# A change to a kernel

A Trainium2 kernel in raw Bass for eight cores. Each change is traced through the code before it is run; then its result is given, and at the end why.

## The inputs

From the reference program:

~~~python
kernel_name = 'mk_macaron_d1_jaxref_1024_85dbb9'
def setup_inputs(seed: int = 0):
    np.random.seed(seed)
    _w = jnp.asarray
    def _L0_attn_setup():
        import jax, jax.numpy as jnp
        import numpy as np
        key = jax.random.key(seed)
        kx, kt = jax.random.split(key)
        b, n, d = (4, 4096, 1024)
        x = jax.random.normal(kx, (b, n, d), dtype=jnp.float32)
        t = jax.random.normal(kt, (n, d), dtype=jnp.float32)
        return {'x': x, 't': t}
    _L0_attn_in = _L0_attn_setup()
    def _L0_ffn_setup():
        import jax, jax.numpy as jnp
        import numpy as np
        DIM = 1024
        HIDDEN = 3072
        SCALE = 1.0 / 127.0
        def _dequant(w_int, dtype):
            return w_int.astype(dtype) * jnp.asarray(SCALE, dtype)
        key = jax.random.key(seed)
        k_x, k_g, k_u, k_d = jax.random.split(key, 4)
        x = jax.random.normal(k_x, (4, 2048, DIM), dtype=jnp.float32)
        w_gate = jax.random.randint(k_g, (HIDDEN, DIM), -127, 128, dtype=jnp.int32)
        w_up = jax.random.randint(k_u, (HIDDEN, DIM), -127, 128, dtype=jnp.int32)
        w_down = jax.random.randint(k_d, (DIM, HIDDEN), -127, 128, dtype=jnp.int32)
        return {'x': x, 'w_gate': w_gate, 'w_up': w_up, 'w_down': w_down}
    _L0_ffn_in = _L0_ffn_setup()
    _d = {
        "L0_attn_x": _L0_attn_in["x"],
        "L0_attn_t": _L0_attn_in["t"],
        "L0_ffn_w_gate": _L0_ffn_in["w_gate"],
        "L0_ffn_w_up": _L0_ffn_in["w_up"],
        "L0_ffn_w_down": _L0_ffn_in["w_down"],
    }
    _x0 = _d["L0_attn_x"]
    _d["L0_attn_x"] = jax.random.normal(jax.random.fold_in(jax.random.key(seed), 1), (8, 8192, 1024), dtype=_x0.dtype)
    del _x0
    return _d
~~~

## The kernel

This version passes the check below. Parts that the changes do not touch are left out, as marked.

~~~python
import contextlib
import math
import numpy as np
import ml_dtypes
import concourse.bass as bass
import concourse.mybir as mybir
from concourse.bass_utils import run_bass_kernel_spmd
F32 = mybir.dt.float32
BF16 = mybir.dt.bfloat16
I32 = mybir.dt.int32
AF = mybir.ActivationFunctionType
ALU = mybir.AluOpType
SEQ, DIM, HID, KLEN = 8192, 1024, 3072, 4096
P = 128
SCALE = float(np.float32(1.0 / 127.0))
EPS = 1e-5
MAGIC = 0x5F3759DF
NTILE = SEQ // P
NBLK = NTILE // 4
NCH = DIM // P
NHT = HID // P
# ... lines 22 to 28 stand in the diff
def _host_constants():
    p = np.arange(P)
    n1p = 2 * (p & 63) + (p >> 6)
    s = np.arange(NS)
# ... lines 33 to 38 stand in the diff
    a = 2 * np.pi * np.outer(n, n) / P
    c_w = np.concatenate([np.cos(a), np.sin(a)], axis=1)
    th = 2 * np.pi * (s[:, None, None] + 0.5) * (n[None, :, None] + 128 * np.arange(64)[None, None, :]) / NFFT
# ... lines 42 to 48 stand in the diff
    def up(self, ins):
        ins.then_inc(self.sem, 1)
        self.n += 1
class Kernel:
    def __init__(self):
# ... lines 54 to 60 stand in the diff
        self.out_h = d("out", [NTILE, P, DIM], F32, kind="ExternalOutput").ap()
        self.s_w = {k: d("s_w" + k, [P, NHT * DIM], BF16, kind="Internal").ap() for k in "gud"}
        self.s_that = d("s_that", [NGRP, P, 2 * NS * P], BF16, kind="Internal").ap()
        self.s_x1 = d("s_x1", [NGRP, P, 64, P], BF16, kind="Internal").ap()
        self.s_win = d("s_win", [NGRP, P, 64, P], BF16, kind="Internal").ap()
        self.s_x2 = d("s_x2", [NTILE, P, DIM], BF16, kind="Internal").ap()
        self.place()
    def at(self, name, cols, dtype, off):
        size = cols * (2 if dtype == BF16 else 4)
        assert off % 64 == 0 and off >= 17408 and off + size <= 229368, (name, off, size)
        return self.nc.alloc_sbuf_tensor_at(name, [P, cols], dtype, offset=off).ap()
    def place(self):
        self.w = {"g": self.at("wg_sb", NHT * DIM, BF16, 17408),
                  "u": self.at("wu_sb", NHT * DIM, BF16, 66560),
                  "d": self.at("wd_sb", NHT * DIM, BF16, 115712)}
        self.hid = self.at("hid", NHT * 512, BF16, 164864)
        self.xb = [self.at("xb0", 4 * DIM, BF16, 203776), self.at("xb1", 4 * DIM, BF16, 189440)]
        self.lnout = [self.at(f"lnout{i}", DIM, BF16, 197632 + 2048 * i) for i in range(3)]
        self.res = [self.at(f"res{i}", 512, F32, 197632 + 2048 * i) for i in range(3)]
        self.ln = self.at("ln", 4 * DIM, BF16, 211968)
        self.xnT = self.at("xnT", NCH * 512, BF16, 220160)
        self.bst = [self.at("bst0", 4 * 12, F32, 228352), self.at("bst1", 4 * 12, F32, 228544)]
        self.mv = [self.at("mv0", 8, F32, 228736), self.at("mv1", 8, F32, 228800)]
# ... lines 84 to 100 stand in the diff
        self.wi = self.at("wi_sb", 2 * P, BF16, 226496)
    def build(self):
        nc = self.nc
        with contextlib.ExitStack() as st:
            self.pair = [st.enter_context(nc.psum_tensor(f"pair{i}", [P, 1024], F32)) for i in range(4)]
            self.pb = [self.pair[i // 2][:, (i % 2) * 512:(i % 2 + 1) * 512] for i in range(8)]
# ... lines 107 to 117 stand in the diff
            self.fs = {}
# ... lines 119 to 132 stand in the diff
                block.vector(self.vector_program)
                block.scalar(self.scalar_program)
                block.gpsimd(self.gpsimd_program)
                block.sync(self.sync_program)
        return nc
    def gpsimd_program(self, g):
# ... lines 139 to 154 stand in the diff
        for i in range(2, NBLK):
            g.wait_ge(s["x1_out"], 64 * (i - 1))
            g.wait_ge(s["l2"], 4 * (i - 1))
            self.load_x(g, i)
        for grp in range(NGRP):
            if grp == 0:
                g.wait_ge(s["x1_out"], 64 * NBLK)
                g.wait_ge(s["down"], 8 * NBLK)
# ... lines 163 to 167 left out
            for q in range(4):
                g.wait_ge(self.c_x2, I2E * grp + 4 * (q + 1))
                g.dma_start(out=self.s_x2.rearrange("j p d -> p j d")[:, 16 * q:16 * q + 16, grp * P:(grp + 1) * P],
                            in_=self.x1[:, 16 * q * P:16 * (q + 1) * P].rearrange("p (j c) -> p j c", j=16)
                            ).then_inc(self.x2_out[q], 16)
    def load_x(self, g, i):
        g.dma_start(out=self.xb[i % 2].rearrange("p (j c) -> p j c", j=4),
                    in_=self.xw[4 * i:4 * i + 4, :, :].rearrange("j p c -> p j c")
                    ).then_inc(self.fs["f1"]["x_in%d" % (i % 2)], 16)
    def cast_weight(self, g, k, q):
        n = NHT * DIM // WCH
# ... lines 179 to 194 stand in the diff
        s = self.fs["f3"]
        for slot in range(3):
            sy.wait_ge(s["o%d" % slot], 16 * ((8 * NBLK - slot + 2) // 3))
    def transposes(self, sy, tag, i):
        s = self.fs[tag]
        xt = self.xnT.rearrange("p (c s) -> p c s", c=NCH)
        if i:
            sy.wait_ge(s["up"], NHT * i)
        for k in range(4):
            sy.wait_ge(s["ln"], 4 * i + k + 1)
            sy.dma_start_transpose(xt[:, :, k * P:(k + 1) * P], self.ln[:, k * DIM:(k + 1) * DIM]
                                   ).then_inc(s["tr"], 16)
    def ffn_sync(self, sy, tag):
        s = self.fs[tag]
        f1 = tag == "f1"
        if not f1:
            sy.wait_ge(self.c_i2, I2E * NGRP)
            self.load_x2(sy, 0)
            self.transposes(sy, tag, 0)
            n = NHT * DIM // WCH
            for q in range(WCH):
                if q == 3:
                    for piece in range(4):
                        sy.wait_ge(self.x2_out[piece], 16 * NGRP)
# ... lines 219 to 221 left out
        for i in range(NBLK):
            if f1 and i:
                self.store_ln2(sy, i - 1)
            if f1 and i == 1:
                n = NHT * DIM // WCH
                for k in "gud":
                    for q in range(WCH):
                        sy.wait_ge(self.w_in[k][q], 16)
                        sy.dma_start(out=self.s_w[k][:, q * n:(q + 1) * n], in_=self.w[k][:, q * n:(q + 1) * n]
                                     ).then_inc(self.w_dump, 16)
            if i + 1 < NBLK:
                self.transposes(sy, tag, i + 1)
            if f1 and i == NBLK - 1:
                sy.wait_ge(s["up"], NHT * NBLK)
# ... lines 236 to 246 stand in the diff
                if not f1:
                    sy.wait_ge(s["ev"], m + 1)
                    sy.dma_start(out=self.out_h[4 * i + k // 2, :, (k % 2) * 512:(k % 2 + 1) * 512],
# ... lines 250 to 257 stand in the diff
                     in_=self.s_x2[4 * i:4 * i + 4, :, :].rearrange("j p d -> p j d")).then_inc(self.fs["f3"]["x_in%d" % (i % 2)], 16)
    def store_ln2(self, sy, i):
        s = self.fs["f1"]
        for k in range(4):
            m = 4 * i + k
            sy.wait_ge(s["l2"], m + 1)
            sy.dma_start(out=self.s_win.rearrange("g p j c -> p j g c")[:, m, :, :],
# ... lines 265 to 289 stand in the diff
        n = NHT * DIM // WCH
        sy.wait_ge(self.c_s2, S2E * NGRP)
# ... lines 292 to 352 stand in the diff
        w_in = self.w_in if f1 else self.w_back
        wg = self.w["g"].rearrange("p (h c q) -> p h c q", h=NHT, c=NCH)
        wu = self.w["u"].rearrange("p (h c q) -> p h c q", h=NHT, c=NCH)
        wd = self.w["d"].rearrange("p (h d) -> p h d", h=NHT)
        xt = self.xnT.rearrange("p (c s) -> p c s", c=NCH)
# ... lines 358 to 370 stand in the diff
            for ht in range(NHT):
                n = i * NHT + ht
                q = ht % 2
                if i == 0 and ht % 6 == 0:
                    t.wait_ge(w_in["g"][ht // 6], 16)
                if n >= 2:
                    t.wait_ge(s["silu"], n - 1)
                for c in range(NCH):
                    ins = t.matmul(pg[q][:, :], wg[:, ht, c, :], xt[:, c, :], start=(c == 0), stop=(c == NCH - 1))
                ins.then_inc(s["gate"], 1)
# ... lines 381 to 384 left out
                for c in range(NCH):
                    ins = t.matmul(pu[q][:, :], wu[:, ht, c, :], xt[:, c, :], start=(c == 0), stop=(c == NCH - 1))
                ins.then_inc(s["up"], 1)
            for k in range(8):
                m = 8 * i + k
                tt, dh = k // 2, k % 2
                if m >= 4:
                    t.wait_ge(s["ev"], m - 3)
                for hc in range(NHT):
                    if i == 0 and k == 0 and hc % 6 == 0:
                        t.wait_ge(w_in["d"][hc // 6], 16)
                    if k == 0 and hc == NHT - 2:
                        t.wait_ge(s["hid"], NHT * (i + 1))
# ... lines 398 to 451 stand in the diff
            pb = self.pb[4 + e % 4]
            if e >= 4:
                t.wait_ge(self.c_x2, I2E * grp + e - 3)
            for jq in range(4):
                for l in (0, 1):
                    n1 = 2 * (4 * e + jq) + l
                    ins = t.matmul(pb[64 * l:64 * l + 64, jq * P:(jq + 1) * P], hv[:, n1, :], zv[0:NR, n1, :],
                                   start=True, stop=True, tile_position=(0, 64 * l))
            ins.then_inc(self.c_i2, 1)
# ... lines 461 to 479 stand in the diff
        for grp in range(NGRP):
# ... lines 481 to 500 stand in the diff
        b = self.bst[which][:, 12 * k:12 * k + 12]
        st.up(v.bn_stats(b[:, 0:6], x[:, k * DIM:k * DIM + 512]))
# ... lines 503 to 513 stand in the diff
        st.up(v.tensor_scalar(y.bitcast(I32), y.bitcast(I32), -1, MAGIC, ALU.mult, ALU.add))
        for _ in range(3):
            v.wait_ge(self.vs, st.n)
            st.up(v.tensor_mul(tmp, y, y))
            v.wait_ge(self.vs, st.n)
            st.up(v.scalar_tensor_tensor(tmp, tmp, -0.5, vv, ALU.mult, ALU.mult))
            v.wait_ge(self.vs, st.n)
            st.up(v.scalar_tensor_tensor(y, tmp, 1.5, y, ALU.add, ALU.mult))
        v.wait_ge(self.vs, st.n)
    def apply(self, v, out, x, which, k):
        return v.tensor_scalar(out, x[:, k * DIM:(k + 1) * DIM], self.mv[which][:, 2 * k:2 * k + 1],
                               self.rs[which][:, k:k + 1], ALU.subtract, ALU.mult)
    def first_norm(self, v, tag, st):
        s = self.fs[tag]
# ... lines 528 to 530 left out
        self.rsqrt(v, st, 0)
        for k in range(4):
            self.apply(v, self.ln[:, k * DIM:(k + 1) * DIM], self.xb[0], 0, k).then_inc(s["ln"], 1)
    def ffn_vector(self, v, tag, st):
        s = self.fs[tag]
        f1 = tag == "f1"
        def ln2(i, k):
            m = 4 * i + k
            if m >= 3:
                v.wait_ge(s["o%d" % (m % 3)], 16 * (m // 3))
            self.apply(v, self.lnout[m % 3][:, :], self.xb[i % 2], 1, k).then_inc(s["l2"], 1)
        for i in range(NBLK):
            xn = self.xb[(i + 1) % 2]
            for ht in range(NHT):
# ... lines 545 to 547 left out
                v.wait_ge(s["up"], n + 1)
                v.tensor_mul(h, h, self.pb[2 + ht % 2][:, :]).then_inc(s["hid"], 1)
                if f1 and i and ht == 0:
                    self.rsqrt(v, st, 1)
                if f1 and i and 1 <= ht <= 4:
                    ln2(i - 1, ht - 1)
                if i + 1 < NBLK:
# ... lines 555 to 558 left out
                    if ht == 18:
                        self.rsqrt(v, st, 0)
                        v.wait_ge(s["tr"], 64 * (i + 1))
                    if 19 <= ht <= 22:
                        k = ht - 19
                        self.apply(v, self.ln[:, k * DIM:(k + 1) * DIM], xn, 0, k).then_inc(s["ln"], 1)
            x = self.xb[i % 2]
            for k in range(8):
                m = 8 * i + k
                xh = x[:, k * 512:(k + 1) * 512]
                v.wait_ge(s["down"], m + 1)
                if f1:
                    v.scalar_tensor_tensor(xh, self.pb[4 + k % 4][:, :], 0.5 * SCALE * SCALE, xh,
                                           ALU.mult, ALU.add).then_inc(s["ev"], 1)
# ... lines 573 to 641 stand in the diff
            s.wait_ge(self.x2_out[q], 16 * NGRP)
        self.ffn_scalar(s, "f3")
    def ffn_scalar(self, sc, tag):
        s = self.fs[tag]
        for n in range(NBLK * NHT):
            ht = n % NHT
# ... lines 648 to 670 stand in the diff
    if "nc" not in _NC:
        _NC["nc"] = Kernel().build()
# ... lines 673 to 683 stand in the diff
    base.update(_host_constants())
    in_maps = []
    for c in range(8):
        m = dict(base)
        m["xw"] = np.ascontiguousarray(tokens(x[c].astype(np.float32), 64).reshape(NTILE, P, DIM))
        in_maps.append(m)
    res = run_bass_kernel_spmd(_NC["nc"], in_maps, core_ids=list(range(8)))
    outs = []
    for c in range(8):
        o = res.results[c]["out"].reshape(64, 2, 64, DIM)
        outs.append(o.transpose(2, 0, 1, 3).reshape(SEQ, DIM))
    return np.stack(outs, axis=0).astype(np.float32)
~~~

## The check

Each version is built for the chip and then run in the instruction-level simulator with its race detector on. The run must end, and the outputs must be finite and agree with the reference within bounds. A version can fail by a data race, a semaphore race, a deadlock, NaN or inf, wrong values, a read of memory that it has not written, or a refusal by the build. The simulator fills memory that was never written with NaN and refuses most reads of bytes that still belong to an earlier tile. The race detector takes semaphore waits and drains, with what follows from them, as order. Queue order serves between TensorE's matmuls and transposes, except in the row-tile case below; on another engine it does not order a compute instruction's write after an earlier compute instruction's read, whatever the distance. It also counts as data races, when nothing orders them, two engines on one PSUM bank and 32-partition quadrant, reads included; two matmuls from different row tiles of one tiling mode into one bank and quadrant; and two Pool instructions in which different Q7 cores both read or both write the same 16 partitions, the cores being counted from each operand's start partition. A wait on an engine's compute instruction covers its earlier compute instructions. Most reads of SBUF or PSUM bytes last written under another tensor's name are refused, padding included.

## Change 1, to the kernel above

~~~diff
--- before.py
+++ after.py
@@ -22,7 +22,9 @@
 NGRP = NCH
 NFFT, NS, NR = 12288, 48, 96
 S1E = P // 8
-S2E = NS // 4
+S2E = 12
+NCK = 4
+CKW = 32 * 2 * NS
 I1E = P // 8
 I2E = 16
 WCH = 4
@@ -33,6 +35,7 @@
     n = np.arange(P)
     ang = 2 * np.pi * np.outer(p & 63, s + 0.5) / NR
     c_f = np.concatenate([np.cos(ang), -np.sin(ang)], axis=1)
+    c_t = c_f[64 * (p >> 6) + (p & 31)]
     g = np.exp(-2j * np.pi * (n1p[:, None, None] * (s[None, :, None] + 0.5) / NFFT
                               + n1p[:, None, None] * n[None, None, :] / P))
     c_g = np.stack([g.real, g.imag], axis=2)
@@ -42,7 +45,7 @@
     c_h = np.zeros((P, P, 64))
     c_h[0:NS], c_h[NS:NR] = (2.0 / NFFT) * np.cos(th), (-2.0 / NFFT) * np.sin(th)
     return {k: np.ascontiguousarray(v.reshape(P, -1)).astype(ml_dtypes.bfloat16)
-            for k, v in (("c_f", c_f), ("c_g", c_g), ("c_w", c_w), ("c_h", c_h))}
+            for k, v in (("c_f", c_f), ("c_t", c_t), ("c_g", c_g), ("c_w", c_w), ("c_h", c_h))}
 class Step:
     def __init__(self, sem):
         self.sem, self.n = sem, 0
@@ -54,7 +57,7 @@
         nc = self.nc = bass.Bass("TRN2", target_bir_lowering=False)
         d = nc.dram_tensor
         self.xw = d("xw", [NTILE, P, DIM], F32, kind="ExternalInput").ap()
-        self.tw = d("tw", [NGRP, 2, 32, 64 * P], F32, kind="ExternalInput").ap()
+        self.tw = d("tw", [NGRP, P, 64 * 64], F32, kind="ExternalInput").ap()
         self.w_h = {k: d("w" + k, [P, NHT * DIM], I32, kind="ExternalInput").ap() for k in "gud"}
         self.c_in = {k: d(k, list(v.shape), BF16, kind="ExternalInput").ap()
                      for k, v in _host_constants().items()}
@@ -84,17 +87,17 @@
         self.rs = [self.at("rs0", 4, F32, 228864), self.at("rs1", 4, F32, 228928)]
         self.var = [self.at("var0", 4, F32, 228992), self.at("var1", 4, F32, 229056)]
         self.tmp = [self.at("tmp0", 4, F32, 229120), self.at("tmp1", 4, F32, 229184)]
-        self.tg = self.at("tg_sb", NS * 2 * P, BF16, 115712)
-        self.tf = self.at("tf_sb", NR, BF16, 140288)
-        self.twin = self.at("twin", 64 * P, BF16, 140480)
-        self.tB = self.at("tB", P * 3 * NS, BF16, 156864)
-        self.tX = [self.at(f"tX{i}", 2048, BF16, 193792 + 4096 * i) for i in (0, 1)]
+        self.tg = self.at("tg_sb", NS * 2 * P, BF16, 103424)
+        self.tf = self.at("tf_sb", NR, BF16, 128000)
+        self.twin = self.at("twin", 64 * 64, BF16, 128192)
+        self.tB = self.at("tB", P * 3 * NS, BF16, 136384)
+        self.tX = self.at("tX", P * 2 * NS, BF16, 173248)
         self.g = self.at("g_sb", NS * 2 * P, BF16, 17408)
         self.f = self.at("f_sb", NR, BF16, 41984)
         self.B = self.at("B", P * 3 * NS, BF16, 42176)
         self.win = self.at("win", 64 * P, BF16, 79040)
-        self.T = [self.at(f"T{i}", 2048, BF16, 95424 + 4096 * i) for i in range(3)]
-        self.pq = [self.at("pq0", 2048, BF16, 115904), self.at("pq1", 2048, BF16, 120000)]
+        self.T = [self.at(f"T{i}", CKW, BF16, 95424 + 2 * CKW * i) for i in range(3)]
+        self.q = self.at("q", CKW, BF16, 113856)
         self.Z = self.at("Z", P * P, BF16, 124096)
         self.x1 = self.at("x1", 64 * P, BF16, 156864)
         self.yh = self.at("yh", 3 * NS * P + 64 * P, BF16, 173248)
@@ -107,11 +110,11 @@
             def sem(name):
                 return st.enter_context(nc.semaphore(name))
             self.vs = sem("vec_step")
-            self.tc_in, self.t_in = sem("tc_in"), sem("t_in")
+            self.tc_in, self.tg_in, self.t_in = sem("tc_in"), sem("tg_in"), sem("t_in")
             self.t_s1, self.t_s1v, self.t_s1s = sem("t_s1"), sem("t_s1v"), sem("t_s1s")
             self.t_neg, self.c_neg = sem("t_neg"), sem("c_neg")
             self.t_s2, self.t_s2v, self.t_s2s = sem("t_s2"), sem("t_s2v"), sem("t_s2s")
-            self.th_out = [sem("th_out0"), sem("th_out1")]
+            self.th_out = sem("th_out")
             self.w_in = {k: [sem(f"w{k}_in{q}") for q in range(WCH)] for k in "gud"}
             self.w_back = {k: [sem(f"w{k}_back{q}") for q in range(WCH)] for k in "gud"}
             self.w_dump = sem("w_dump")
@@ -119,14 +122,14 @@
             for t in ("f1", "f3"):
                 self.fs[t] = {k: sem(t + k) for k in (
                     "x_in0", "x_in1", "ln", "tr", "gate", "up", "silu", "hid", "down", "ev",
-                    "o0", "o1", "o2", "x1_out", "l2")}
+                    "o0", "o1", "o2", "x1_out", "l2", "last")}
             self.c_cst, self.c_hw = sem("c_cst"), sem("c_hw")
             self.win_in, self.x1_in = sem("win_in"), sem("x1_in")
             self.x2_out = [sem(f"x2_out{q}") for q in range(4)]
             self.th_in = [sem(f"th_in{i}") for i in range(3)]
-            self.c_s1, self.c_b = sem("c_s1"), sem("c_b")
+            self.c_s1, self.c_bs, self.c_bv = sem("c_s1"), sem("c_bs"), sem("c_bv")
             self.c_s2, self.c_x, self.c_mul = sem("c_s2"), sem("c_x"), sem("c_mul")
-            self.c_i1, self.c_zv, self.c_zs = sem("c_i1"), sem("c_zv"), sem("c_zs")
+            self.c_i1, self.c_z = sem("c_i1"), sem("c_z")
             self.c_i2, self.c_x2 = sem("c_i2"), sem("c_x2")
             with nc.Block() as block:
                 block.tensor(self.tensor_program)
@@ -139,16 +142,16 @@
         s = self.fs["f1"]
         for grp in range(NGRP):
             if grp:
-                g.wait_ge(self.t_s1, S1E * grp)
-            for l in (0, 1):
-                g.dma_start(out=self.twin[64 * l:64 * l + 32, :], in_=self.tw[grp, l, :, :]).then_inc(self.t_in, 16)
+                g.wait_ge(self.t_s1, 8 * grp)
+            g.dma_start(out=self.twin[:, :], in_=self.tw[grp, :, :]).then_inc(self.t_in, 16)
             if grp == 0:
                 self.load_x(g, 0)
             if grp < WCH:
                 self.cast_weight(g, "g", grp)
-                self.cast_weight(g, "u", grp)
-        for half in (0, 1):
-            g.wait_ge(self.th_out[half], 16 * 3 * NGRP)
+                if grp < WCH - 1:
+                    self.cast_weight(g, "u", grp)
+        g.wait_ge(self.th_out, 16 * NGRP)
+        self.cast_weight(g, "u", WCH - 1)
         self.load_x(g, 1)
         for q in range(WCH):
             self.cast_weight(g, "d", q)
@@ -179,16 +182,14 @@
         g.dma_start(out=self.w[k][:, q * n:(q + 1) * n], in_=self.w_h[k][:, q * n:(q + 1) * n]
                     ).then_inc(self.w_in[k][q], 16)
     def sync_program(self, sy):
-        sy.dma_start(out=self.tg[:, :], in_=self.c_in["c_g"][:, :]).then_inc(self.tc_in, 16)
-        sy.dma_start(out=self.tf[:, :], in_=self.c_in["c_f"][:, :]).then_inc(self.tc_in, 16)
-        for grp in range(NGRP):
-            for ck in range(6):
-                sy.wait_ge(self.t_s2v, 6 * grp + ck + 1)
-                sy.wait_ge(self.t_s2s, 6 * grp + ck + 1)
-                sy.dma_start(out=self.s_that[grp, :, ck * 2048:(ck + 1) * 2048], in_=self.tX[ck % 2][:, :]
-                             ).then_inc(self.th_out[ck % 2], 16)
-            if grp == 0:
+        sy.dma_start(out=self.tf[:, :], in_=self.c_in["c_t"][:, :]).then_inc(self.tc_in, 16)
+        sy.dma_start(out=self.tg[:, :], in_=self.c_in["c_g"][:, :]).then_inc(self.tg_in, 16)
+        for grp in range(NGRP):
+            if grp == 1:
                 self.transposes(sy, "f1", 0)
+            sy.wait_ge(self.t_s2v, S2E // 2 * (grp + 1))
+            sy.wait_ge(self.t_s2s, S2E // 2 * (grp + 1))
+            sy.dma_start(out=self.s_that[grp, :, :], in_=self.tX[:, :]).then_inc(self.th_out, 16)
         self.ffn_sync(sy, "f1")
         self.conv_sync(sy)
         self.ffn_sync(sy, "f3")
@@ -236,11 +237,20 @@
                 sy.wait_ge(self.w_dump, 16 * 3 * WCH)
                 sy.dma_start(out=self.g[:, :], in_=self.c_in["c_g"][:, :]).then_inc(self.c_cst, 16)
                 sy.dma_start(out=self.f[:, :], in_=self.c_in["c_f"][:, :]).then_inc(self.c_cst, 16)
+                for slot in range(3):
+                    sy.wait_ge(s["o%d" % slot], 16 * ((4 * (NBLK - 1) - slot + 2) // 3))
+                sy.dma_start(out=self.win[:, 0:60 * P], in_=self.s_win[0, :, 0:60, :].rearrange("p j c -> p (j c)")
+                             ).then_inc(self.win_in, 16)
             for k in range(8):
                 m = 8 * i + k
                 if f1 and k % 2 == 1:
                     j = 4 * i + k // 2
                     sy.wait_ge(s["ev"], m + 1)
+                    if i == NBLK - 1:
+                        sy.wait_ge(s["l2"], j + 1)
+                        sy.dma_start(out=self.s_win.rearrange("g p j c -> p j g c")[:, j, :, :],
+                                     in_=self.ln[:, (k // 2) * DIM:(k // 2 + 1) * DIM].rearrange(
+                                         "p (g c) -> p g c", g=NGRP)).then_inc(s["last"], 16)
                     sy.dma_start(out=self.s_x1.rearrange("g p j c -> p j g c")[:, j, :, :],
                                  in_=self.xb[i % 2][:, (k // 2) * DIM:(k // 2 + 1) * DIM].rearrange(
                                      "p (g c) -> p g c", g=NGRP)).then_inc(s["x1_out"], 16)
@@ -250,8 +260,6 @@
                                  in_=self.res[m % 3][:, :]).then_inc(s["o%d" % (m % 3)], 16)
             if not f1 and i + 2 < NBLK:
                 self.load_x2(sy, i + 2)
-        if f1:
-            self.store_ln2(sy, NBLK - 1)
     def load_x2(self, sy, i):
         sy.wait_ge(self.x2_out[i // 4], 16 * NGRP)
         sy.dma_start(out=self.xb[i % 2].rearrange("p (j d) -> p j d", j=4),
@@ -265,25 +273,23 @@
                          in_=self.lnout[m % 3].rearrange("p (g c) -> p g c", g=NGRP)).then_inc(s["o%d" % (m % 3)], 16)
     def conv_sync(self, sy):
         s = self.fs["f1"]
-        for slot in range(3):
-            sy.wait_ge(s["o%d" % slot], 16 * ((4 * NBLK - slot + 2) // 3))
-        self.load_win(sy, 0)
+        sy.wait_ge(s["last"], 64)
+        sy.dma_start(out=self.win[:, 60 * P:], in_=self.s_win[0, :, 60:64, :].rearrange("p j c -> p (j c)")
+                     ).then_inc(self.win_in, 16)
         sy.wait_ge(s["down"], 8 * NBLK)
         sy.wait_ge(s["tr"], 64 * NBLK)
-        for ck in range(3):
-            self.load_that(sy, 0, ck)
+        for n in range(3):
+            self.load_that(sy, n)
         sy.dma_start(out=self.yh[:, 3 * NS * P:], in_=self.c_in["c_h"][:, :]).then_inc(self.c_hw, 16)
         sy.dma_start(out=self.wi[:, :], in_=self.c_in["c_w"][:, :]).then_inc(self.c_hw, 16)
         sy.wait_ge(self.c_s1, S1E)
         self.load_win(sy, 1)
         for grp in range(NGRP):
-            for ck in range(3, 6):
-                sy.wait_ge(self.c_mul, 6 * grp + ck - 2)
-                self.load_that(sy, grp, ck)
-            if grp + 1 < NGRP:
-                for ck in range(3):
-                    sy.wait_ge(self.c_mul, 6 * grp + ck + 4)
-                    self.load_that(sy, grp + 1, ck)
+            for ck in range(NCK):
+                n = NCK * grp + ck
+                if n + 3 < NCK * NGRP:
+                    sy.wait_ge(self.c_mul, n + 1)
+                    self.load_that(sy, n + 3)
             if grp + 2 < NGRP:
                 sy.wait_ge(self.c_s1, S1E * (grp + 2))
                 self.load_win(sy, grp + 2)
@@ -292,61 +298,68 @@
         for q in range(WCH):
             sy.dma_start(out=self.w["g"][:, q * n:(q + 1) * n], in_=self.s_w["g"][:, q * n:(q + 1) * n]
                          ).then_inc(self.w_back["g"][q], 16)
-        sy.wait_ge(self.c_mul, 6 * NGRP)
+        sy.wait_ge(self.c_mul, NCK * NGRP)
         for q in range(WCH):
             sy.dma_start(out=self.w["u"][:, q * n:(q + 1) * n], in_=self.s_w["u"][:, q * n:(q + 1) * n]
                          ).then_inc(self.w_back["u"][q], 16)
     def load_win(self, sy, grp):
         sy.dma_start(out=self.win[:, :], in_=self.s_win[grp, :, :, :].rearrange("p j c -> p (j c)")
                      ).then_inc(self.win_in, 16)
-    def load_that(self, sy, grp, ck):
-        sy.dma_start(out=self.T[ck % 3][:, :], in_=self.s_that[grp, :, ck * 2048:(ck + 1) * 2048]
-                     ).then_inc(self.th_in[ck % 3], 16)
+    def load_that(self, sy, n):
+        grp, ck = n // NCK, n % NCK
+        sy.dma_start(out=self.T[n % 3][:, :], in_=self.s_that[grp, :, ck * CKW:(ck + 1) * CKW]
+                     ).then_inc(self.th_in[n % 3], 16)
     def tensor_program(self, t):
-        t.wait_ge(self.tc_in, 32)
+        t.wait_ge(self.tc_in, 16)
         for grp in range(NGRP):
             self.t_group_tensor(t, grp)
         self.ffn_tensor(t, "f1")
         t.wait_ge(self.c_cst, 32)
-        self.s1_tensor(t, 0)
+        for e in range(S1E):
+            self.s1_unit(t, 0, e)
         t.wait_ge(self.c_hw, 32)
         for grp in range(NGRP):
             self.s2_tensor(t, grp)
-            if grp + 1 < NGRP:
-                self.s1_tensor(t, grp + 1)
-            self.inverse_tensor(t, grp)
+            for e in range(I1E):
+                self.i1_unit(t, grp, e)
+                if grp + 1 < NGRP:
+                    self.s1_unit(t, grp + 1, e)
+            self.i2_tensor(t, grp)
         self.ffn_tensor(t, "f3")
     def t_group_tensor(self, t, grp):
         winv = self.twin.rearrange("p (j c) -> p j c", j=64)
         Bv = self.tB.rearrange("p (a k c) -> p a k c", a=3, c=P)
         gv = self.tg.rearrange("p (s a q) -> p s a q", s=NS, a=2)
-        t.wait_ge(self.t_in, 32 * (grp + 1))
-        for e in range(S1E):
-            pb = self.pair[2 + e % 2]
-            u = S1E * grp + e
+        t.wait_ge(self.t_in, 16 * (grp + 1))
+        for u in range(8):
+            half = [self.pair[2 * (u % 2)], self.pair[2 * (u % 2) + 1]]
             if u >= 2:
-                t.wait_ge(self.t_s1s if e % 2 == 0 else self.t_s1v, (u - 2) // 2 + 1)
-            for c in range(8 * e, 8 * e + 8):
-                o = (c % 8 // 4) * 512 + c % 4 * NR
-                for l in (0, 1):
-                    ins = t.matmul(pb[64 * l:64 * l + 64, o:o + NR], winv[64 * l:64 * l + 32, :, c],
-                                   self.tf[64 * l:64 * l + 32, :], start=True, stop=True,
-                                   tile_position=(64 * l, 64 * l))
+                t.wait_ge(self.t_s1s, 8 * grp + u - 1)
+                t.wait_ge(self.t_s1v, 8 * grp + u - 1)
+            elif grp:
+                t.wait_ge(self.t_s2s, S2E // 2 * (grp - 1) + 5 + u)
+                t.wait_ge(self.t_s2v, S2E // 2 * (grp - 1) + 5 + u)
+            for c in range(8):
+                o = (c // 4) * 512 + c % 4 * NR
+                for h in (0, 1):
+                    for l in (0, 1):
+                        r = 64 * l + 32 * h
+                        ins = t.matmul(half[h][64 * l:64 * l + 64, o:o + NR], winv[r:r + 32, :, 8 * u + c],
+                                       self.tf[r:r + 32, :], start=True, stop=True, tile_position=(r, 64 * l))
             ins.then_inc(self.t_s1, 1)
+        if grp == 0:
+            t.wait_ge(self.tg_in, 16)
         for e in range(S2E):
-            u = S2E * grp + e
             if e in (0, 3):
                 t.wait_ge(self.t_neg, 2 * grp + (1 if e == 0 else 2))
-            if u >= 2:
-                t.wait_ge(self.t_s2s if e % 2 == 0 else self.t_s2v, (u - 2) // 2 + 1)
-            self.s2_matmuls(t, self.pair[e % 2], gv, Bv, e).then_inc(self.t_s2, 1)
-    def s2_matmuls(self, t, pb, gv, Bv, e):
-        for sq in range(4):
-            k = 4 * e + sq
-            o = pb[:, 256 * sq:256 * sq + 256]
-            t.matmul(o, gv[:, k, 0, :], Bv[:, 1:3, k, :], start=True, stop=False)
-            ins = t.matmul(o, gv[:, k, 1, :], Bv[:, 0:2, k, :], start=False, stop=True)
-        return ins
+            if e >= 4:
+                t.wait_ge(self.t_s2s if e % 2 == 0 else self.t_s2v, S2E // 2 * grp + (e - 4) // 2 + 1)
+            for sq in range(4):
+                k = 4 * e + sq
+                o = self.pair[e % 4][:, 256 * sq:256 * sq + 256]
+                t.matmul(o, gv[:, k, 0, :], Bv[:, 1:3, k, :], start=True, stop=False)
+                ins = t.matmul(o, gv[:, k, 1, :], Bv[:, 0:2, k, :], start=False, stop=True)
+            ins.then_inc(self.t_s2, 1)
     def ffn_tensor(self, t, tag):
         s = self.fs[tag]
         f1 = tag == "f1"
@@ -358,13 +371,10 @@
         hid = self.hid.rearrange("p (h s) -> p h s", h=NHT)
         pg, pu, pd = self.pb[0:2], self.pb[2:4], self.pb[4:8]
         if f1:
-            t.wait_ge(self.t_s1s, S1E // 2 * NGRP)
-            t.wait_ge(self.t_s1v, S1E // 2 * NGRP)
             t.wait_ge(self.t_s2s, S2E // 2 * NGRP)
             t.wait_ge(self.t_s2v, S2E // 2 * NGRP)
         else:
-            t.wait_ge(self.c_zs, 12 * NGRP)
-            t.wait_ge(self.c_zv, 4 * NGRP)
+            t.wait_ge(self.c_z, I1E * NGRP)
             t.wait_ge(self.c_x2, I2E * NGRP)
         for i in range(NBLK):
             t.wait_ge(s["tr"], 64 * (i + 1))
@@ -398,54 +408,65 @@
                     ins = t.matmul(pd[k % 4][:, :], hid[:, hc, tt * P:(tt + 1) * P],
                                    wd[:, hc, dh * 512:(dh + 1) * 512], start=(hc == 0), stop=(hc == NHT - 1))
                 ins.then_inc(s["down"], 1)
-    def s1_tensor(self, t, grp):
+    def s1_unit(self, t, grp, e):
         winv = self.win.rearrange("p (j c) -> p j c", j=64)
-        t.wait_ge(self.win_in, 16 * (grp + 1))
-        if grp == 0:
-            t.wait_ge(self.fs["f1"]["ev"], 8 * NBLK)
-        if grp >= 2:
-            t.wait_ge(self.c_x2, I2E * (grp - 1))
-        for e in range(S1E):
-            pb = self.pair[2 + e % 2]
-            if e >= 2:
-                t.wait_ge(self.c_b, S1E * grp + e - 1)
-            for c in range(8 * e, 8 * e + 8):
-                o = (c % 8 // 4) * 512 + c % 4 * NR
-                for l in (0, 1):
-                    ins = t.matmul(pb[64 * l:64 * l + 64, o:o + NR], winv[64 * l:64 * l + 64, :, c],
-                                   self.f[64 * l:64 * l + 64, :], start=True, stop=True,
-                                   tile_position=(64 * l, 64 * l))
-            ins.then_inc(self.c_s1, 1)
+        if e == 0:
+            t.wait_ge(self.win_in, 16 * (grp + 2))
+            if grp == 0:
+                t.wait_ge(self.fs["f1"]["ev"], 8 * NBLK)
+            else:
+                t.wait_ge(self.c_x2, I2E * (grp - 1))
+        pb = self.pair[2 + e % 2]
+        if e >= 2:
+            self.wait_b(t, grp, e - 2)
+        for c in range(8 * e, 8 * e + 8):
+            o = (c % 8 // 4) * 512 + c % 4 * NR
+            for l in (0, 1):
+                ins = t.matmul(pb[64 * l:64 * l + 64, o:o + NR], winv[64 * l:64 * l + 64, :, c],
+                               self.f[64 * l:64 * l + 64, :], start=True, stop=True,
+                               tile_position=(64 * l, 64 * l))
+        ins.then_inc(self.c_s1, 1)
+    def wait_b(self, eng, grp, e):
+        if e < 10:
+            eng.wait_ge(self.c_bs, 10 * grp + e + 1)
+        else:
+            eng.wait_ge(self.c_bv, 6 * grp + e - 9)
     def s2_tensor(self, t, grp):
         Bv = self.B.rearrange("p (a k c) -> p a k c", a=3, c=P)
         gv = self.g.rearrange("p (s a q) -> p s a q", s=NS, a=2)
         for e in range(S2E):
-            if e in (0, 3):
+            if e in (0, 1):
                 t.wait_ge(self.c_neg, 2 * grp + (1 if e == 0 else 2))
             if e >= 2:
                 t.wait_ge(self.c_x, S2E * grp + e - 1)
-            self.s2_matmuls(t, self.pair[e % 2], gv, Bv, e).then_inc(self.c_s2, 1)
-    def inverse_tensor(self, t, grp):
+            c0 = 64 * (e // 6)
+            for sq in range(8):
+                k = 8 * (e % 6) + sq
+                o = self.pair[e % 2][:, 128 * sq:128 * sq + 128]
+                t.matmul(o, gv[:, k, 0, :], Bv[:, 1:3, k, c0:c0 + 64], start=True, stop=False)
+                ins = t.matmul(o, gv[:, k, 1, :], Bv[:, 0:2, k, c0:c0 + 64], start=False, stop=True)
+            ins.then_inc(self.c_s2, 1)
+    def i1_unit(self, t, grp, e):
+        pb = self.pair[e % 2]
+        if e % 4 == 0:
+            t.wait_ge(self.c_mul, NCK * grp + e // 4 + 1)
+        if e < 2:
+            t.wait_ge(self.c_x, S2E * (grp + 1))
+        else:
+            t.wait_ge(self.c_z, I1E * grp + e - 1)
+        for cq in range(8):
+            a = 3 * NS * (8 * e + cq)
+            o = pb[:, cq * P:(cq + 1) * P]
+            t.matmul(o, self.yh[:, a + NS:a + NS + P], self.wi[:, 0:P], start=True, stop=False)
+            ins = t.matmul(o, self.yh[:, a:a + P], self.wi[:, P:2 * P], start=False, stop=True)
+        ins.then_inc(self.c_i1, 1)
+    def i2_tensor(self, t, grp):
         hv = self.yh[0:NR, 3 * NS * P:].rearrange("p (n q) -> p n q", n=P)
         zv = self.Z.rearrange("p (n c) -> p n c", c=P)
-        t.wait_ge(self.c_mul, 6 * (grp + 1))
-        for e in range(I1E):
-            pb = self.pair[e % 2]
-            if e >= 2:
-                if (e - 2) % 4 == 3:
-                    t.wait_ge(self.c_zv, 4 * grp + (e - 1) // 4)
-                else:
-                    t.wait_ge(self.c_zs, 12 * grp + (e - 1) - (e - 1) // 4)
-            for cq in range(8):
-                c = 8 * e + cq
-                o = pb[:, cq * P:(cq + 1) * P]
-                t.matmul(o, self.yh[:, 3 * NS * c + NS:3 * NS * c + NS + P], self.wi[:, 0:P], start=True, stop=False)
-                ins = t.matmul(o, self.yh[:, 3 * NS * c:3 * NS * c + P], self.wi[:, P:2 * P], start=False, stop=True)
-            ins.then_inc(self.c_i1, 1)
-        t.wait_ge(self.c_zs, 12 * (grp + 1))
-        t.wait_ge(self.c_zv, 4 * (grp + 1))
+        t.wait_ge(self.c_z, I1E * (grp + 1))
         if grp + 1 < NGRP:
-            t.wait_ge(self.c_b, S1E * (grp + 2))
+            self.wait_b(t, grp + 1, S1E - 2)
+            self.wait_b(t, grp + 1, S1E - 1)
         else:
             t.wait_ge(self.c_x2, I2E * grp)
         for e in range(I2E):
@@ -461,19 +482,17 @@
     def vector_program(self, v):
         st = Step(self.vs)
         for grp in range(NGRP):
-            for e in range(1, S1E, 2):
-                v.wait_ge(self.t_s1, S1E * grp + e + 1)
-                self.s1_copy(v.tensor_copy, self.tB, e).then_inc(self.t_s1v, 1)
-            v.wait_ge(self.t_s1v, S1E // 2 * (grp + 1))
-            v.wait_ge(self.t_s1s, S1E // 2 * (grp + 1))
+            for u in range(8):
+                v.wait_ge(self.t_s1, 8 * grp + u + 1)
+                self.s1_copy(v.tensor_copy, self.tB, 8 + u, self.pair[2 * (u % 2) + 1]).then_inc(self.t_s1v, 1)
+            v.wait_ge(self.t_s1v, 8 * (grp + 1))
+            v.wait_ge(self.t_s1s, 8 * (grp + 1))
             self.negate(v, self.tB, self.t_neg)
+            if grp:
+                v.wait_ge(self.th_out, 16 * grp)
             for e in range(1, S2E, 2):
-                ck = e // 2
-                u = 3 * grp + ck // 2
                 v.wait_ge(self.t_s2, S2E * grp + e + 1)
-                if u:
-                    v.wait_ge(self.th_out[ck % 2], 16 * u)
-                self.s2_copy(v.tensor_copy, self.tx_slots(e), e).then_inc(self.t_s2v, 1)
+                self.tx_copy(v.tensor_copy, e).then_inc(self.t_s2v, 1)
             if grp == 0:
                 self.first_norm(v, "f1", st)
         self.ffn_vector(v, "f1", st)
@@ -481,20 +500,18 @@
             self.conv_vector(v, grp, st)
         self.first_norm(v, "f3", st)
         self.ffn_vector(v, "f3", st)
-    def s1_copy(self, copy, B, e):
+    def s1_copy(self, copy, B, e, pb):
         return copy(B[:, NS * P:].rearrange("p (k b c) -> p k b c", k=NR, c=4)[:, :, 2 * e:2 * e + 2, :],
-                    self.pair[2 + e % 2].rearrange("p (b w) -> p b w", b=2)[:, :, 0:4 * NR].rearrange(
-                        "p b (c k) -> p k b c", c=4))
+                    pb.rearrange("p (b w) -> p b w", b=2)[:, :, 0:4 * NR].rearrange("p b (c k) -> p k b c", c=4))
     def negate(self, v, B, sem):
         for a, b in ((0, 12 * P), (12 * P, NS * P)):
             v.tensor_scalar(B[:, a:b], B[:, 2 * NS * P + a:2 * NS * P + b], -1.0, None, ALU.mult).then_inc(sem, 1)
     def i1_copy(self, copy, e):
         return copy(self.Z[0:NR, :].rearrange("p (n c) -> p n c", c=P)[:, :, 8 * e:8 * e + 8],
                     self.pair[e % 2][0:NR, :].rearrange("p (c n) -> p n c", c=8))
-    def s2_copy(self, copy, out, e):
-        return copy(out, self.pair[e % 2].rearrange("p (s r c) -> p c r s", s=4, r=2))
-    def tx_slots(self, e):
-        return self.tX[e // 2 % 2].rearrange("p (c r s) -> p c r s", c=P, r=2)[:, :, :, 4 * (e % 2):4 * (e % 2) + 4]
+    def tx_copy(self, copy, e):
+        tv = self.tX.rearrange("p (c r s) -> p c r s", c=P, r=2)
+        return copy(tv[:, :, :, 4 * e:4 * e + 4], self.pair[e % 4].rearrange("p (s r c) -> p c r s", s=4, r=2))
     def planes(self):
         return self.yh[:, 0:3 * NS * P].rearrange("p (c a s) -> p c a s", c=P, a=3)
     def tile_stats(self, v, st, x, which, k):
@@ -503,11 +520,11 @@
         st.up(v.bn_stats(b[:, 6:12], x[:, k * DIM + 512:(k + 1) * DIM]))
         v.wait_ge(self.vs, st.n)
         st.up(v.bn_aggr(self.mv[which][:, 2 * k:2 * k + 2], b))
-    def rsqrt(self, v, st, which):
-        mv = self.mv[which].rearrange("p (k two) -> p k two", two=2)
-        vv, y, tmp = self.var[which], self.rs[which], self.tmp[which]
+    def rsqrt(self, v, st, which, k0=0, k1=4):
+        mv = self.mv[which].rearrange("p (k two) -> p k two", two=2)[:, k0:k1, :]
+        vv, y, tmp = (t[:, k0:k1] for t in (self.var[which], self.rs[which], self.tmp[which]))
         v.wait_ge(self.vs, st.n)
-        st.up(v.tensor_scalar(vv[:, :], mv[:, :, 1], 1.0, EPS, ALU.mult, ALU.add))
+        st.up(v.tensor_scalar(vv, mv[:, :, 1], 1.0, EPS, ALU.mult, ALU.add))
         v.wait_ge(self.vs, st.n)
         st.up(v.tensor_single_scalar(y.bitcast(I32), vv.bitcast(I32), 1, ALU.logical_shift_right))
         v.wait_ge(self.vs, st.n)
@@ -573,69 +590,70 @@
                     if k % 2 == 1:
                         v.wait_ge(s["ev"], m + 1)
                         self.tile_stats(v, st, x, 1, k // 2)
+                        if i == NBLK - 1:
+                            tt = k // 2
+                            self.rsqrt(v, st, 1, tt, tt + 1)
+                            self.apply(v, self.ln[:, tt * DIM:(tt + 1) * DIM], x, 1, tt).then_inc(s["l2"], 1)
                 else:
                     if m >= 3:
                         v.wait_ge(s["o%d" % (m % 3)], 16 * (m // 3))
                     v.scalar_tensor_tensor(self.res[m % 3][:, :], self.pb[4 + k % 4][:, :], 0.5 * SCALE * SCALE, xh,
                                            ALU.mult, ALU.add).then_inc(s["ev"], 1)
-        if f1:
-            self.rsqrt(v, st, 1)
-            for k in range(4):
-                ln2(NBLK - 1, k)
     def conv_vector(self, v, grp, st):
+        yv = self.planes()
+        Q = self.q.rearrange("p (c r s) -> p c r s", c=32, r=2)
         if grp == 0:
             v.wait_ge(self.fs["f1"]["x1_out"], 64 * NBLK)
             v.wait_ge(self.fs["f1"]["down"], 8 * NBLK)
-            for slot in range(3):
-                v.wait_ge(self.fs["f1"]["o%d" % slot], 16 * ((4 * NBLK - slot + 2) // 3))
-            v.wait_ge(self.c_b, S1E)
-            self.negate(v, self.B, self.c_neg)
-        Pt, Qt = (t.rearrange("p (c r s) -> p c r s", c=P, r=2) for t in self.pq)
-        yv = self.planes()
-        for ck in range(6):
-            n = 6 * grp + ck
-            sl = slice(8 * ck, 8 * ck + 8)
-            X = yv[:, :, 1:3, sl]
-            T = self.T[ck % 3].rearrange("p (c r s) -> p c r s", c=P, r=2)
-            v.wait_ge(self.c_x, S2E * grp + 2 * (ck + 1))
-            v.wait_ge(self.th_in[ck % 3], 16 * (2 * grp + ck // 3 + 1))
+            v.wait_ge(self.fs["f1"]["last"], 64)
+            self.last_units(v, 0)
+        for ck in range(NCK):
+            n = NCK * grp + ck
+            cs = slice(32 * ck, 32 * ck + 32)
+            T = self.T[n % 3].rearrange("p (c r s) -> p c r s", c=32, r=2)
+            if ck % 2 == 0:
+                v.wait_ge(self.c_x, S2E * grp + 6 * (ck // 2 + 1))
+            v.wait_ge(self.th_in[n % 3], 16 * (n // 3 + 1))
             if n:
                 v.wait_ge(self.c_mul, n)
-            v.tensor_mul(Pt, X, T)
-            v.tensor_mul(Qt[:, :, 0, :], X[:, :, 0, :], T[:, :, 1, :])
-            st.up(v.tensor_mul(Qt[:, :, 1, :], X[:, :, 1, :], T[:, :, 0, :]))
+            v.tensor_mul(Q[:, :, 0, :], yv[:, cs, 1, :], T[:, :, 1, :])
+            st.up(v.tensor_mul(Q[:, :, 1, :], yv[:, cs, 2, :], T[:, :, 0, :]))
             v.wait_ge(self.vs, st.n)
-            v.tensor_sub(yv[:, :, 1, sl], Pt[:, :, 0, :], Pt[:, :, 1, :])
-            st.up(v.tensor_add(yv[:, :, 2, sl], Qt[:, :, 0, :], Qt[:, :, 1, :]))
+            st.up(v.tensor_mul(T, yv[:, cs, 1:3, :], T))
             v.wait_ge(self.vs, st.n)
-            v.tensor_scalar(yv[:, :, 0, sl], yv[:, :, 2, sl], -1.0, None, ALU.mult).then_inc(self.c_mul, 1)
+            v.tensor_sub(yv[:, cs, 1, :], T[:, :, 0, :], T[:, :, 1, :])
+            st.up(v.tensor_add(yv[:, cs, 2, :], Q[:, :, 0, :], Q[:, :, 1, :]))
+            v.wait_ge(self.vs, st.n)
+            v.tensor_scalar(yv[:, cs, 0, :], yv[:, cs, 2, :], -1.0, None, ALU.mult).then_inc(self.c_mul, 1)
         if grp + 1 < NGRP:
-            v.wait_ge(self.c_b, S1E * (grp + 2))
-            self.negate(v, self.B, self.c_neg)
-        for e in range(3, I1E, 4):
-            v.wait_ge(self.c_i1, I1E * grp + e + 1)
-            self.i1_copy(v.tensor_copy, e).then_inc(self.c_zv, 1)
+            self.last_units(v, grp + 1)
         v.wait_ge(self.x1_in, 16 * (grp + 1))
         for e in range(I2E):
             v.wait_ge(self.c_i2, I2E * grp + e + 1)
             xs = self.x1[:, e * 512:(e + 1) * 512]
             v.tensor_add(xs, xs, self.pb[4 + e % 4][:, :]).then_inc(self.c_x2, 1)
+    def last_units(self, v, grp):
+        for e in range(10, S1E):
+            v.wait_ge(self.c_s1, S1E * grp + e + 1)
+            self.s1_copy(v.tensor_copy, self.B, e, self.pair[2 + e % 2]).then_inc(self.c_bv, 1)
+        v.wait_ge(self.c_bv, 6 * (grp + 1))
+        v.wait_ge(self.c_bs, 10 * (grp + 1))
+        self.negate(v, self.B, self.c_neg)
     def scalar_program(self, s):
         for grp in range(NGRP):
-            for e in range(0, S1E, 2):
-                s.wait_ge(self.t_s1, S1E * grp + e + 1)
-                self.s1_copy(s.copy, self.tB, e).then_inc(self.t_s1s, 1)
+            for u in range(8):
+                s.wait_ge(self.t_s1, 8 * grp + u + 1)
+                self.s1_copy(s.copy, self.tB, u, self.pair[2 * (u % 2)]).then_inc(self.t_s1s, 1)
+            if grp:
+                s.wait_ge(self.th_out, 16 * grp)
             for e in range(0, S2E, 2):
-                ck = e // 2
-                u = 3 * grp + ck // 2
                 s.wait_ge(self.t_s2, S2E * grp + e + 1)
-                if u:
-                    s.wait_ge(self.th_out[ck % 2], 16 * u)
-                self.s2_copy(s.copy, self.tx_slots(e), e).then_inc(self.t_s2s, 1)
-        for half in (0, 1):
-            s.wait_ge(self.th_out[half], 16 * 3 * NGRP)
+                self.tx_copy(s.copy, e).then_inc(self.t_s2s, 1)
+        s.wait_ge(self.th_out, 16 * NGRP)
         self.ffn_scalar(s, "f1")
-        self.s1_scalar(s, 0)
+        s.wait_ge(self.w_dump, 16 * 3 * WCH)
+        for e in range(10):
+            self.s1_unit_scalar(s, 0, e)
         for grp in range(NGRP):
             self.conv_scalar(s, grp)
         for q in range(4):
@@ -648,23 +666,22 @@
             sc.wait_ge(s["gate"], n + 1)
             sc.activation(self.hid[:, ht * 512:(ht + 1) * 512], self.pb[ht % 2][:, :], AF.Silu, scale=SCALE
                           ).then_inc(s["silu"], 1)
-    def s1_scalar(self, s, grp):
-        if grp == 0:
-            s.wait_ge(self.w_dump, 16 * 3 * WCH)
-        for e in range(S1E):
-            s.wait_ge(self.c_s1, S1E * grp + e + 1)
-            self.s1_copy(s.copy, self.B, e).then_inc(self.c_b, 1)
+    def s1_unit_scalar(self, s, grp, e):
+        s.wait_ge(self.c_s1, S1E * grp + e + 1)
+        self.s1_copy(s.copy, self.B, e, self.pair[2 + e % 2]).then_inc(self.c_bs, 1)
     def conv_scalar(self, s, grp):
         yv = self.planes()
         for e in range(S2E):
+            c0, k0 = 64 * (e // 6), 8 * (e % 6)
             s.wait_ge(self.c_s2, S2E * grp + e + 1)
-            self.s2_copy(s.copy, yv[:, :, 1:3, 4 * e:4 * e + 4], e).then_inc(self.c_x, 1)
-        if grp + 1 < NGRP:
-            self.s1_scalar(s, grp + 1)
+            s.copy(yv[:, c0:c0 + 64, 1:3, k0:k0 + 8],
+                   self.pair[e % 2].rearrange("p (s r c) -> p c r s", s=8, r=2)).then_inc(self.c_x, 1)
         for e in range(I1E):
-            if e % 4 != 3:
-                s.wait_ge(self.c_i1, I1E * grp + e + 1)
-                self.i1_copy(s.copy, e).then_inc(self.c_zs, 1)
+            s.wait_ge(self.c_i1, I1E * grp + e + 1)
+            s.copy(self.Z[0:NR, :].rearrange("p (n c) -> p n c", c=P)[:, :, 8 * e:8 * e + 8],
+                   self.pair[e % 2][0:NR, :].rearrange("p (c n) -> p n c", c=8)).then_inc(self.c_z, 1)
+            if grp + 1 < NGRP and e < 10:
+                self.s1_unit_scalar(s, grp + 1, e)
 _NC = {}
 def kernel(L0_attn_x, L0_attn_t, L0_ffn_w_gate, L0_ffn_w_up, L0_ffn_w_down):
     x = np.asarray(L0_attn_x)
@@ -673,11 +690,11 @@
     def tokens(a, n2):
         return a.reshape(n2, 64, 2, DIM).transpose(1, 2, 0, 3)
     t = tokens(np.asarray(L0_attn_t, dtype=np.float32), 32)
-    t = t.reshape(64, 2, 32, NGRP, P).transpose(3, 1, 2, 0, 4)
+    t = t.reshape(64, 2, 32, NGRP, 2, 64).transpose(3, 1, 4, 2, 0, 5)
     wt = [np.asarray(w, dtype=np.int32).reshape(NHT, P, NCH, P).transpose(3, 0, 2, 1)
           for w in (L0_ffn_w_gate, L0_ffn_w_up)]
     wd = np.asarray(L0_ffn_w_down, dtype=np.int32).reshape(DIM, NHT, P).transpose(2, 1, 0)
-    base = {"tw": np.ascontiguousarray(t.reshape(NGRP, 2, 32, 64 * P)),
+    base = {"tw": np.ascontiguousarray(t.reshape(NGRP, P, 64 * 64)),
             "wg": np.ascontiguousarray(wt[0].reshape(P, -1)),
             "wu": np.ascontiguousarray(wt[1].reshape(P, -1)),
             "wd": np.ascontiguousarray(wd.reshape(P, -1))}
~~~

### Trace

1. The diff, hunk by hunk.
 - Constants: `S2E = 12`, `NCK = 4`, `CKW` = 3072; new constant `c_t`.
 - `tw` becomes [NGRP, P, 4096].
 - Layout: tg, tf, twin, tB and tX move; T becomes three buffers of 6144 B; `q` replaces `pq`.
 - Semaphores: `tg_in`, one `th_out`, `last`, `c_bs`/`c_bv`, `c_z`.
 - Pool queue: one twin DMA per group; the cast of u piece 3 is deferred.
 - Sync: one s_that store per group; most of win loaded early; the last four ln2 tiles go through `ln`; 32-channel T chunks.
 - TensorE: t-stage units of four row tiles; s2 in channel halves; i1 interleaved with the next group's s1.
 - Vector and Scalar: split copies, per-tile `rsqrt`, multiplication by channel chunk.
 - Host: new transpose of t.

2. t-stage layout. tg 103424+24576=128000, tf to 128192, twin to 136384, tB to 173248, tX to 197824. Does tg meet the u weights? u piece 3 is 66560+3·12288=103424 to 115712, which overlaps tg. It closes: `g.wait_ge(self.th_out, 16 * NGRP)` precedes `self.cast_weight(g, "u", WCH - 1)`. tX overlaps hid, xb1 and 192 B of lnout0. Scalar waits for th_out before its first silu, `load_x(g, 1)` comes after the same wait, and lnout is written only after Vector's waits on `up`, which rest on silu.

3. t-stage matmuls. The host order is (grp, l, h, n, j, c), so partition 64l+32h+n matches `r = 64 * l + 32 * h`, and `c_t` uses p&31. Do row tiles collide in PSUM? `half[h]` gives each h its own pair, and l gives its own quadrants, so no bank and quadrant gets two row tiles. The Trainium skill's PSUM page makes that the condition. Operand starts 0, 32, 64 and 96 are legal row positions.

4. t-stage counts. Unit u=2 waits for t_s1s and t_s1v ≥ 8grp+1, the copies of u=0. s2 e=4 waits for t_s2s ≥ 6grp+1, e=5 for t_s2v ≥ 6grp+1. Next group u=0 waits for 6(grp-1)+5 on both: e=8 (pair 0) and e=9 (pair 1). u=1 waits for the sixth: e=10 and e=11. s2 starts after t_neg, which follows every s1 copy. tX is rewritten after `th_out` 16·grp. All close.

5. Sync order in the t stage. Group 1 begins with `transposes`, which waits for `ln`; Vector gives that after group 0's copies, whose wait is already met. No cycle.

6. The last f1 block. The wait for `o` uses 60 tiles: (60-slot+2)//3 = 20 per slot, all issued by `store_ln2(sy, 14)`. win (79040 to 95424) lies in wu, and `up` = 384 and `w_dump` are waited for first. Vector writes `ln` after `down`, which implies TensorE's wait for `tr` 1024, so the transposes have read it. Does the per-tile `rsqrt` spoil another tile? It touches only column tt of rs, var and tmp, and apply follows the closing wait. l2 goes from 60 to 61..64, matching `j + 1`. `last` reaches 64 before `s_win[0, :, 60:64, :]` is read, and win_in 32 counts both pieces.

7. Forward s1 and s2. s1_unit(grp+1) waits for `c_x2` 16·grp, so pairs 2 and 3 are free of the previous i2. c_bs gives ten units, c_bv six; unit 15 is 6grp+6. s2 e=0 uses k 0..7, within the first negate's 12; e=1 asks for the second. The output is (s r c) with s=8, c=64, as the scalar copy reads it. Closes.

8. T and q. T ends at 95424+18432=113856, q at 120000, below Z at 124096. load_that n+3 waits for c_mul n+1, after T[n%3] was last used. In-place `tensor_mul(T, ...)` comes after the two Q products have read T, separated by a vs wait. Closes.

9. i1 against the multiplication by chunk. Is a wait on one chunk enough for unit e? A unit covers channels 8e..8e+7, and
 `if e % 4 == 0: t.wait_ge(self.c_mul, NCK * grp + e // 4 + 1)`.
 Units 0..3 are let go after chunk 0, channels 0..31. The stationary read is `self.yh[:, a + NS:a + NS + P]` with a = 144c. A channel has 144 elements, so this covers elements 48..175 of channel c: planes 1 and 2, then 32 elements of channel c+1's plane 0. For c=0 the neighbour is in the same chunk. At e=3, cq=7, c=31 the neighbour is channel 32, in chunk 1. The second matmul, a..a+127, stays inside its channel.

10. Who writes channel 32's plane 0? Vector in ck=1: `v.tensor_scalar(yv[:, cs, 0, :], yv[:, cs, 2, :], -1.0, ...)`, whose own increment makes c_mul 4grp+2. Unit 3's waits are c_mul 4grp+1 (from e=0), c_x 12(grp+1) (from e=0 and e=1) and c_z 16grp+2, besides the s1 waits in between: win_in, c_x2 of earlier groups, c_bs up to unit 0. None follows that write; c_mul 4grp+2 is first demanded at e=4. In the other direction, Vector's ck=1 waits for c_x, th_in and c_mul, none of which follows c_i1 of unit 3. So TensorE reads and Vector writes the same 64 bytes per partition with no order either way. The old code waited for `c_mul, 6 * (grp + 1)` before any i1, so its overlap was ordered.

11. The same occurs at e=7 (c=63, channel 64) and e=11 (c=95, channel 96), in every group. At c=127 the excess falls on c_h, covered by c_hw. The surplus output rows 96..127 are never copied, as `[0:NR, :]` shows, so the values stay right.

12. Another name for it in group 0: channel 32 starts at 173248+32·288=182464, inside old hid. If TensorE reads before Vector writes, the bytes still belong to hid and the read is refused. Which happens depends on timing. i1 starts after c_x 12, when chunk 1 may be well under way, and units 2 and 3 wait for Scalar copies interleaved with s1 copies. The two times are close.

13. Remaining places. i2 waits for c_z 16(grp+1) and for units 14 and 15 of the next s1. The reload of u waits for c_mul 32, after T and q are done. Both close.

14. Weighing: the missing order at c=31 holds on every schedule, while the stale-name read holds only if TensorE comes first in group 0. The forecast is a data race on yh between unit 3's stationary read and chunk 1's negated plane, with a refused read of old hid bytes as the close second.

Verdict before the run: it fails with a data race (chance of passing: 4 in 100).

### Result

The version failed with a data race.

~~~text
RaceCondition: Single-core race (core 0)
READ(yh_82) without proper synchronization with prior op WRITE(yh_82) which is DVE instruction #1592, but this READ is only synchronized with DVE instructions through #1586.
Prior Instruction I-33958 : DVE TensorScalarPtr out=[dt.bfloat16@yh_82_set+4608:[[26624, 128], [144, 32], [1, 48]]] in=[dt.bfloat16@yh_82_set+4704:[[26624, 128], [144, 32], [1, 48]], -1] op0=AluOpType.mult reverse0=False op1=AluOpType.bypass reverse1=False apply_transpose=False is_tensor_scalar_addr=False is_scalar_tensor_tensor=False is_tensor_tensor_scan=False negate_second_output=False  update:S[c_mul]++1
Current Instruction I-13863 :  PE Matmult out=[dt.float32@pair1_set+896:[[1024, 128], [1, 128]]] in=[dt.bfloat16@wi_sb_83_set:[[256, 128], [1, 128]], dt.bfloat16@yh_82_set+4512:[[26624, 128], [1, 128]]] start_tensor_calc=True stop_tensor_calc=False tile_size=(128, 128) tile_position=(0, 0) 
~~~

## Trying a fix

Steps 9 to 11 found it. PE's read at 4512 = 144·31 + 48 runs past channel 31 into 4608 = 144·32, written by DVE #1592. Reading only the `NR` needed columns also cures channels 63, 95 and 127; an added wait would only order an unused read.

~~~diff
--- before.py
+++ after.py
@@ -457,7 +457,7 @@
         for cq in range(8):
             a = 3 * NS * (8 * e + cq)
-            o = pb[:, cq * P:(cq + 1) * P]
-            t.matmul(o, self.yh[:, a + NS:a + NS + P], self.wi[:, 0:P], start=True, stop=False)
-            ins = t.matmul(o, self.yh[:, a:a + P], self.wi[:, P:2 * P], start=False, stop=True)
+            o = pb[0:NR, cq * P:(cq + 1) * P]
+            t.matmul(o, self.yh[:, a + NS:a + NS + NR], self.wi[:, 0:P], start=True, stop=False)
+            ins = t.matmul(o, self.yh[:, a:a + NR], self.wi[:, P:2 * P], start=False, stop=True)
         ins.then_inc(self.c_i1, 1)
     def i2_tensor(self, t, grp):
~~~

The operands now cover elements 48..143 and 0..95 of their own channel, so each chunk's `c_mul` wait suffices. Rows 0..95 keep their values, and the Scalar copy reads only `[0:NR, :]`. No count or space changes. The 96-row output starts at partition 0, and both matmuls of a pair write the same rows. The remaining risk is a second fault that the first stop hid, in later groups or in f3; recounted waits show none. Chance of passing: 88 in 100.

The patched version passed the check.

The pass confirms the narrowed operands and the kept values; it was not run on a chip. The patch cures the fault for the check, adds no wait, and keeps the chunked release. A wait for the next chunk at e=3, 7 and 11 would also serve, but makes those units wait for bytes that no used result needs. "also cures channels 63, 95 and 127" is wrong for 127: its excess fell on c_h, already ordered by `c_hw`.

## Why change 1 failed

The rule comes from the check's message and the code: a read must be ordered against every other engine's write of the bytes it touches, unused ones included. In the earlier kernel `t.wait_ge(self.c_mul, 6 * (grp + 1))` ordered every plane before any i1 matmul, so the overlong operands did no harm there. The surplus stationary columns produce only output rows 96 to 127, and the Scalar copy takes `[0:NR, :]`.

On a chip. Only the checker objects to this; by the code and the pages no harm to the result on a chip follows (not run).

On a chip. Only the checker objects to this; by the code and the pages no harm to the result on a chip follows (not run).

The trace in hindsight. The forecast was right. Steps 9 and 10 decided it and hold. One detail of step 10 is inexact: chunk 1 has no wait on c_x of its own, since `if ck % 2 == 0:` places that wait at chunks 0 and 2. Chunk 1 comes after chunk 0's, so the conclusion stands.

Step 12's second fault, a refused read of old hid bytes, did not show: in the reported pair the write came first. The patched version cannot meet it at this place, since no i1 operand leaves its own channel. Step 11's further spills, past channels 63 and 95, are not shown by the message but follow from the same arithmetic, and the patch removes them too. Step 12's timing estimate was a guess.

To carry over. When a wait for a whole buffer is split into waits per chunk, compute the full extent of each operand at every chunk's edge, padding columns included. Either check that the chunk owning the excess is already waited for, or cut the operand to the columns whose results are used.
